# A change to a kernel

A Trainium2 kernel in raw Bass. Each change is traced through the code before it is run; then its result is given, and at the end why.

## The inputs

From the reference program:

~~~python
kernel_name = 'mk_xattn_ffn_d1_seqx_r4_040e11'
~~~

The reference program's inputs, by name, type and shape:

~~~text
x: float32 [128, 128, 256]
ctx_1024: float32 [128, 128, 256]
L0_xattn_Wq: float32 [256, 256]
L0_xattn_bq: float32 [256]
L0_xattn_Wk: float32 [256, 256]
L0_xattn_bk: float32 [256]
L0_xattn_Wv: float32 [256, 256]
L0_xattn_bv: float32 [256]
L0_xattn_Wo: float32 [256, 256]
L0_xattn_bo: float32 [256]
L0_ffn_router_w: float32 [32, 256]
L0_ffn_router_b: float32 [32]
L0_ffn_weights1: float32 [32, 256, 64]
L0_ffn_bias1: float32 [32, 64]
L0_ffn_weights2: float32 [32, 64, 256]
L0_ffn_bias2: float32 [32, 256]
~~~

## The kernel

This version passes the check below. Parts that the changes do not touch are left out, as marked.

~~~python
from contextlib import ExitStack
import numpy as np
import concourse.bass as bass
from concourse import mybir
F32 = mybir.dt.float32
F32R = mybir.dt.float32r
BF16 = mybir.dt.bfloat16
I32 = mybir.dt.int32
U32 = mybir.dt.uint32
ALU = mybir.AluOpType
ACT = mybir.ActivationFunctionType
AX = mybir.AxisListType
P = 128
HD = 16
QB = 4
ROW = 260
COL_TOKEN, COL_EXPERT, COL_MEAN, COL_RSTD = 256, 257, 258, 259
NOWHERE = 1 << 30
EPS = 1e-5
RING = 20
GP = 4
W1R = 5
W1C = 192
LAG = 6
DEEP = 4
AT_ONCE = 4
FIRST_PAGES = 40
SCALE = HD ** -0.5
HI_LO = ((0, 0), (0, 1), (1, 0))
ROUND = 1.5 * 2.0 ** 30
C_IDENT, C_TRI, C_MASK, C_SEL, C_DOWN, C_TOKEN, C_ONE = 0, 128, 256, 258, 262, 294, 298
C_ALL = 299
def constants():
    c = np.zeros((P, C_ALL), np.float32)
    p = np.arange(P)
    c[:, C_IDENT:C_IDENT + P] = np.eye(P)
    c[:, C_TRI:C_TRI + P] = p[:, None] < p[None, :]
    c[:, C_MASK:C_MASK + 2] = p[:, None] // HD % 2 == np.arange(2)
    c[:, C_SEL:C_SEL + 4] = -1.0 * (p[:, None] % 32 == np.arange(4))
    c[:, C_DOWN:C_DOWN + 32] = 32 - np.arange(32)
    c[:, C_TOKEN:C_TOKEN + QB] = p[:, None] + P * np.arange(QB)
    c[64, C_ONE] = 1.0
    return c
def build(nc, x, ctxT, wq, wk, wv, wo, bq, bk, bv, bo, wr, rb, w1, w2, consts, out):
    NB = x.shape[0]
    D = x.shape[2]
    NQ = NB // QB
    E = wr.shape[2]
    HID = w2.shape[0] - 1
    TOKENS = NB * P
    PAGES = -(-(TOKENS // P + E) // RING) * RING
    x_q = x.rearrange("(q b) t d -> q t b d", b=QB)
    out_rows = out.rearrange("b t d -> (b t) d")
    pages = nc.dram_tensor("pages", (PAGES * P, ROW), F32).ap()
    page_view = pages.rearrange("(n p) c -> p n c", p=P)
    ctx = ExitStack()
    with ctx:
        def sb(name, shape, dt=F32):
            return ctx.enter_context(nc.sbuf_tensor(name, [P] + shape, dt))
        def ps(name):
            return ctx.enter_context(nc.psum_tensor(name, [P, 512], F32))
        def sem(name):
            return ctx.enter_context(nc.semaphore(name))
        cst = sb("cst", [C_ALL])
        wqkv = sb("wqkv", [3, 2, 2, D], F32R)
        wo_s = sb("wo_s", [2, D])
        wr_s = sb("wr_s", [2, E])
        bq_s, bk_s = sb("bq_s", [2]), sb("bk_s", [2])
# ... lines 69 to 77 left out
        xn, xn2 = sb("xn", [QB, D]), sb("xn2", [QB, D])
        xnT = sb("xnT", [2, 2, QB * P], F32R)
        xn2T = sb("xn2T", [2, QB * P])
        cT = sb("cT", [2, QB * P])
        cHi, cLo = sb("cHi", [2, 2, QB * P], F32R), sb("cLo", [2, 2, QB * P], F32R)
        qk = sb("qk", [6144])
        qM = qk[:, 0:4096].rearrange("p (a m c t) -> p a m c t", a=2, m=2, c=2)
        kT = qk[:, 4096:6144].rearrange("p (a c t) -> p a c t", a=2, c=2)
        qMh = qM.bitcast(BF16).rearrange("p a m c (t w) -> p a m c t w", w=2)[:, :, :, :, :, 1]
        kTh = kT.bitcast(BF16).rearrange("p a c (t w) -> p a c t w", w=2)[:, :, :, :, 1]
        arena = sb("arena", [8192])
        pt = arena[:, 0:4096].rearrange("p (a g i k) -> p a g i k", a=2, g=4, i=4)
        vs = arena[:, 4096:8192].rearrange("p (a u h d) -> p a u h d", a=2, u=QB, h=16)
        wraw = arena[:, 0:6 * D].rearrange("p (w i d) -> p w i d", w=3, i=2)
        mx, mxT = sb("mx", [P], BF16), sb("mxT", [P], BF16)
        tr, inv, nrm, aT = sb("tr", [512]), sb("inv", [16]), sb("nrm", [2 * P]), sb("aT", [2, P])
# ... lines 94 to 118 left out
        w1p = cT[:, :, :].rearrange("p c t -> p (c t)")[:, 0:W1R * W1C].rearrange("p (n c) -> p n c", c=W1C)
        sc = [ps(f"sc{g}") for g in range(4)]
        mb = [ps("m0"), ps("m1")]
        pA, pB = ps("pA"), ps("pB")
        m1h = mb[1][:, :].bitcast(BF16)
        names = """ld_c0 ld_c1 ld_cst ld_wk ld_wq ld_wv ld_b ld_wo ld_wr ld_w1 ld_w2 fill fill0 fill1 fill2 fill3
          pool_init dve_init cst_ready mask_ready wk_hi wq_hi wv_hi wk_lo wq_lo wv_lo w2_zero ex_init
          bvT_done bvT_out bo_done bo_out rbT_done rbp_out rb4_out
          S_done T_done PV_done O_done V_done proj_done mxT_done xnT_done xn2T_done lg_done lgT_done rk_done
          exp_out V_out proj_out xnT_out xn2T_out lgs_out rk_out xn_out xn2_out
          max_out mxT_out tr_out inv_out nrm_out aT_out x2_out sq_out stat1_out agg1_out xnTl_out
# ... lines 130 to 134 left out
          scattered table_in page_in0 page_in1 page_in2 page_in3 page_in4 wrote0 wrote1 wrote2 wrote3 wrote4
          w1_out pn_out pT_done h_done y_done pT_out h_out po_out""".split()
        names += [f"ld_x{k}_{u}" for k in range(4) for u in range(QB)]
        S = {n: sem(n) for n in names}
        def after(eng, name, per, q, k):
            eng.wait_ge(S[name], q * per + k + 1)
        block = ctx.enter_context(nc.Block())
        def live(q):
            return 0 <= q < NQ
        def back(s, u, n):
            d, v = divmod(u - n, QB)
            return s + d, v
        def chunk_of(s, u):
            return (s + 2, 0) if u == 3 else (s + 1, u + 1)
        @block.sync
        def _(sp):
            def load_x(q, u):
                sp.dma_start(xs[:, q % 4, u], x[q * QB + u]).then_inc(S[f"ld_x{q % 4}_{u}"], 16)
            def load_ctx(q, c):
                if q >= 1:
                    after(sp, "ctx_out", 1, q - 1, 0)
                sp.dma_start(cT[:, c], ctxT[q, :, c]).then_inc(S[f"ld_c{c}"], 16)
            for u in range(QB):
                load_x(0, u)
            sp.dma_start(cst[:, :], consts).then_inc(S["ld_cst"], 16)
            load_ctx(0, 0)
            load_ctx(0, 1)
            sp.dma_start(wraw[:, 1], wk).then_inc(S["ld_wk"], 16)
            sp.dma_start(wraw[:, 0], wq).then_inc(S["ld_wq"], 16)
            sp.dma_start(wraw[:, 2], wv).then_inc(S["ld_wv"], 16)
            for dst, src in ((bq_s[:, :], bq), (bk_s[:, :], bk), (bv_s[:, :], bv), (bo_s[:, :], bo), (rb_s[:, :], rb)):
                sp.dma_start(dst, src).then_inc(S["ld_b"], 16)
            sp.dma_start(wo_s[:, :, :], wo).then_inc(S["ld_wo"], 16)
            for u in range(QB):
                load_x(1, u)
            sp.dma_start(wr_s[:, :, :], wr).then_inc(S["ld_wr"], 16)
            load_ctx(1, 0)
            load_ctx(1, 1)
            for u in range(QB):
                load_x(2, u)
            load_ctx(2, 0)
            load_ctx(2, 1)
            for u in range(QB):
                load_x(3, u)
            sp.wait_ge(S["pool_init"], 6)
            sp.dma_start(page_view[:, 0:FIRST_PAGES, :],
                         empty[:, :].unsqueeze(1).to_broadcast([P, FIRST_PAGES, ROW])).then_inc(S["fill"], 16)
            load_ctx(3, 0)
            load_ctx(3, 1)
            for q in range(NQ):
                for u in range(QB):
                    after(sp, "x2_out", 4, q, u)
                    if live(q + 4):
                        load_x(q + 4, u)
                    n = FIRST_PAGES + 4 * q + u
                    if n < PAGES:
                        sp.dma_start(page_view[:, n, :], empty[:, :]).then_inc(S[f"fill{q % 4}"], 16)
                    if u == 3 and live(q + 4):
                        load_ctx(q + 4, 0)
                    if u == 0 and q >= 1 and live(q + 3):
                        load_ctx(q + 3, 1)
                if q == 1:
                    sp.dma_start(w2s[64:P, :, :], empty[64:P, 0:D].unsqueeze(1).to_broadcast([64, E, D])).then_inc(S["w2_zero"], 16)
                if q == 5:
                    sp.wait_ge(S["w2_zero"], 16)
                    sp.dma_start(w2s[0:HID + 1, :, :], w2).then_inc(S["ld_w2"], 16)
            after(sp, "T_done", 16, NQ - 1, 15)
            sp.dma_start(w1s, w1).then_inc(S["ld_w1"], 16)
            sp.wait_ge(S["scattered"], 64 * NQ)
            with nc.allow_non_contiguous_dma(reason="one word of each page"):
                sp.dma_start(table, pages.rearrange("(n p) c -> n p c", p=P)[:, 0, COL_EXPERT:COL_EXPERT + 1]
                             .rearrange("n c -> c n").bitcast(I32)).then_inc(S["table_in"], 16)
            for n in range(0, PAGES, GP):
                g = n % RING // GP
                if n >= RING:
                    sp.wait_ge(S[f"wrote{g}"], n // RING * (16 * GP))
                sp.dma_start(pr[:, g * GP:(g + 1) * GP, :], page_view[:, n:n + GP, :]).then_inc(S[f"page_in{g}"], 16)
            for g in range(RING // GP):
                sp.wait_ge(S[f"wrote{g}"], 16 * GP * (PAGES // RING))
        @block.gpsimd
        def _(pool):
# ... lines 216 to 227 left out
            def rstd1(q):
                r, m, g = rs1[:, q % 2, :], nm1[:, q % 2, :], ag1[:, q % 2]
                after(pool, "agg1_out", 4, q, 3)
                if q >= 2:
                    after(pool, "xn_out", 2, q - 2, 1)
                pool.tensor_scalar(r, g[:, :, 1], EPS, None, ALU.add).then_inc(S["var1_out"], 1)
                after(pool, "var1_out", 1, q, 0)
                pool.tensor_tensor(r, r, half[:, :], ALU.pow).then_inc(S["pow1_out"], 1)
                after(pool, "pow1_out", 1, q, 0)
                pool.tensor_tensor(m, g[:, :, 0], r, ALU.mult).then_inc(S["mr1_out"], 1)
                after(pool, "mr1_out", 1, q, 0)
                pool.tensor_scalar(m, m, -1.0, None, ALU.mult).then_inc(S["rstd1_out"], 1)
# ... lines 240 to 253 left out
            def add_bo(q):
                if q == 0:
                    pool.wait_ge(S["bo_out"], 1)
                after(pool, "xn_out", 2, q, 1)
                pool.tensor_tensor(xs[:, q % 4], xs[:, q % 4], bo_s[:, :].unsqueeze(1).to_broadcast([P, QB, D]),
                                   ALU.add).then_inc(S["xb_out"], 1)
            def split(q):
                for c in range(2):
                    pool.wait_ge(S[f"ld_c{c}"], q * 16 + 16)
                if q >= 2:
                    after(pool, "V_done", 4, q - 2, 3)
                pool.tensor_copy(cHi[:, q % 2], cT[:, :, :]).then_inc(S["ctx_hi"], 1)
                after(pool, "ctx_hi", 1, q, 0)
                pool.tensor_tensor(cLo[:, q % 2], cT[:, :, :], cHi[:, q % 2].bitcast(F32), ALU.subtract).then_inc(S["ctx_out"], 1)
            def meta(q):
                if q == 0:
                    pool.wait_ge(S["ld_cst"], 16)
                    pool.tensor_copy(tok[:, :], cst[:, C_TOKEN:C_TOKEN + QB]).then_inc(S["tok_out"], 1)
                after(pool, "idx_out", 1, q, 0)
                pool.tensor_scalar(expert[:, :], idx[:, :], -1.0, float(E), ALU.mult, ALU.add).then_inc(S["expert_out"], 1)
                after(pool, "tok_out", 1, q, 0)
                pool.tensor_copy(row[:, q % 4, :, COL_TOKEN].bitcast(I32), tok[:, :])
                after(pool, "expert_out", 1, q, 0)
                pool.tensor_copy(row[:, q % 4, :, COL_EXPERT].bitcast(I32), expert[:, :]).then_inc(S["meta_out"], 1)
                pool.tensor_scalar(tok[:, :], tok[:, :], float(QB * P), None, ALU.add).then_inc(S["tok_out"], 1)
            def each(t):
                return t[:, :].unsqueeze(1).to_broadcast([P, QB, E])
            def fresh_pages(q):
                after(pool, "rk_out", 1, q, 0)
# ... lines 283 to 324 left out
                after(pool, "slot_int", 1, q, 0)
                after(pool, "meta_out", 1, q, 0)
                for u in range(QB):
                    pool.indirect_dma_start(
                        pages, bass.IndirectOffsetOnAxis(slot_i[:, u:u + 1], 0), row[:, q % 4, u, :], None,
                        bounds_check=last_slot, oob_is_err=False).then_inc(S["scattered"], 16)
            rstd1(0)
            split(0)
            split(1)
            for s in range(-1, NQ + 3):
                if live(s - 1):
                    rstd2(s - 1, 0)
                if live(s - 3):
                    place(s - 3)
                if live(s + 2):
                    rstd1(s + 2)
                if s >= 0 and live(s + 2):
                    split(s + 2)
                if live(s - 1):
                    rstd2(s - 1, 1)
# ... lines 345 to 355 left out
                    out_rows, bass.IndirectOffsetOnAxis(pr[:, r, COL_TOKEN:COL_TOKEN + 1].bitcast(U32), 0),
                    pr[:, r, 0:D], None, bounds_check=last_token, oob_is_err=False).then_inc(S[f"wrote{r // GP}"], 16)
        @block.scalar
        def _(act):
            act.wait_ge(S["ld_wk"], 16)
            act.activation(wqkv[:, 1, 0], wraw[:, 1], ACT.Copy).then_inc(S["wk_hi"], 1)
            act.wait_ge(S["ld_wq"], 16)
            act.activation(wqkv[:, 0, 0], wraw[:, 0], ACT.Copy, scale=SCALE).then_inc(S["wq_hi"], 1)
            act.wait_ge(S["ld_wv"], 16)
            act.activation(wqkv[:, 2, 0], wraw[:, 2], ACT.Copy).then_inc(S["wv_hi"], 1)
            def norm1(q, u):
                after(act, "rstd1_out", 1, q, 0)
                ins = act.activation(xn[:, u, :], xs[:, q % 4, u, :], ACT.Identity,
                                     scale=rs1[:, q % 2, u:u + 1], bias=nm1[:, q % 2, u:u + 1])
                if u % 2:
                    ins.then_inc(S["xn_out"], 1)
            def norm2(q, u):
                after(act, "rstd2_out", 2, q, u // 2)
                if u == 0:
                    after(act, "sq_out", 4, q, 2)
                ins = act.activation(xn2[:, u, :], row[:, q % 4, u, 0:D], ACT.Identity,
                                     scale=row[:, q % 4, u, COL_RSTD:COL_RSTD + 1],
                                     bias=row[:, q % 4, u, COL_MEAN:COL_MEAN + 1])
                if u % 2:
                    ins.then_inc(S["xn2_out"], 1)
            def squares(q, u):
                after(act, "x2_out", 4, q, u)
                act.activation(xn2[:, 2 * (u // 3), :], row[:, q % 4, u, 0:D], ACT.Square, scale=D ** -0.5,
                               accum_out=row[:, q % 4, u, COL_RSTD:COL_RSTD + 1]).then_inc(S["sq_out"], 1)
            def xnT_copy(q, h):
                after(act, "xnT_done", 2, q, h)
                act.activation(xnT[:, 0, :, 2 * P * h:2 * P * (h + 1)], pA[:, :].rearrange("p (c t) -> p c t", c=2),
                               ACT.Copy).then_inc(S["xnT_out"], 1)
            def xn2T_copy(q, h):
                after(act, "xn2T_done", 2, q, h)
                act.activation(xn2T[:, :, 2 * P * h:2 * P * (h + 1)], pA[:, :].rearrange("p (c t) -> p c t", c=2),
                               ACT.Copy).then_inc(S["xn2T_out"], 1)
            def exps(q, u):
                for g in range(4):
                    after(act, "T_done", 16, q, 4 * u + g)
                    act.activation(pt[:, u % 2, g].rearrange("p i k -> p (i k)"), sc[g][:, :], ACT.Exp).then_inc(S["exp_out"], 1)
            def v_copy(q, u):
                after(act, "V_done", 4, q, u)
                act.activation(vs[:, q % 2, u, :, 0:HD], sc[0][:, 0:D].rearrange("p (h d) -> p h d", d=HD),
                               ACT.Copy).then_inc(S["V_out"], 1)
            def proj_copy(q, n):
                after(act, "proj_done", 4, q, n)
                c = n % 2
                if n < 2:
                    ins = act.activation(kT[:, q % 2, c], pA[:, :], ACT.Identity, bias=bk_s[:, c:c + 1])
                else:
                    for m in range(2):
                        ins = act.activation(qM[:, q % 2, m, c], pA[:, :], ACT.Identity,
                                             scale=cst[:, C_MASK + m:C_MASK + m + 1], bias=bqm[:, m, c:c + 1])
                ins.then_inc(S["proj_out"], 1)
            def logits_copy(q):
                after(act, "lg_done", 1, q, 0)
                act.activation(lgs[:, :], sc[1][:, 0:P], ACT.Identity, bias=rbp[:, 0:1]).then_inc(S["lgs_out"], 1)
            def logits_across(q):
                after(act, "lgT_done", 1, q, 0)
                if q >= 1:
                    after(act, "eq_out", 1, q - 1, 0)
                act.activation(lg[:, :, :].rearrange("p u e -> p (u e)"), sc[1][:, 0:P], ACT.Copy).then_inc(S["lg_out"], 1)
            def rank_copy(q):
                after(act, "rk_done", 1, q, 0)
                if q >= 1:
                    after(act, "own_slots", 1, q - 1, 0)
                act.activation(rks[:, :], sc[1][:, 0:(QB + 1) * E], ACT.Copy).then_inc(S["rk_out"], 1)
            act.wait_ge(S["ld_b"], 80)
            for s in range(-2, NQ + 2):
                for u in range(QB):
                    if u < 2 and live(s + 1):
                        xnT_copy(s + 1, u)
                    if u >= 2 and live(s - 1):
                        xn2T_copy(s - 1, u - 2)
                    q2, u2 = back(s, u, 2)
                    if u == 0 and live(s + 1):
                        norm1(s + 1, 2)
                    if u in (1, 2) and live(s - 1):
                        norm2(s - 1, u)
                    if u == 3 and live(s + 2):
                        norm1(s + 2, 0)
                    if live(q2):
                        squares(q2, u2)
                    if live(s):
                        exps(s, u)
                    if live(s + 1):
                        v_copy(s + 1, u)
                    if u == 3 and live(s - 1):
                        if s == 1:
                            act.wait_ge(S["rbp_out"], 1)
                        logits_copy(s - 1)
                    if u == 0 and live(s - 2):
                        logits_across(s - 2)
                    if u == 2 and live(s - 2):
                        rank_copy(s - 2)
                    if u == 0 and live(s + 1):
                        norm1(s + 1, 3)
                    if u == 2 and live(s - 1):
                        norm2(s - 1, 3)
                    if u == 3 and live(s + 2):
                        norm1(s + 2, 1)
                    q, n = chunk_of(s, u)
                    if live(q):
                        if q == 0 and n == 2:
                            act.wait_ge(S["mask_ready"], 1)
                        proj_copy(q, n)
                    if u == 0 and live(s - 1):
                        norm2(s - 1, 0)
            def pnT_copy(n):
                after(act, "pT_done", 1, n, 0)
                act.activation(pnT[:, n % DEEP, :], sc[n % 2][:, 0:256], ACT.Copy).then_inc(S["pT_out"], 1)
            def h_copy(n):
                after(act, "h_done", 1, n, 0)
                act.activation(hT[0:HID, n % DEEP, :], sc[2 + n % 2][0:HID, 0:P], ACT.Relu,
                               bias=w1p[0:HID, n % W1R, 2 * HID:2 * HID + 1]).then_inc(S["h_out"], 1)
            for n in range(PAGES + 2):
                if n < PAGES:
# ... lines 474 to 477 left out
        def _(dve):
# ... lines 479 to 482 left out
            def own(name, value, ins):
                ins.then_inc(S[name], 1)
                dve.wait_ge(S[name], value)
            def stats1(q, batches):
                if batches[0] == 0 and q >= 2:
                    after(dve, "rstd1_out", 1, q - 2, 0)
                if q >= 1:
                    after(dve, "agg1_out", 4, q - 1, batches[-1])
                for u in batches:
                    dve.wait_ge(S[f"ld_x{q % 4}_{u}"], q // 4 * 16 + 16)
                    dve.bn_stats(st1[:, u, :], xs[:, q % 4, u, :]).then_inc(S["stat1_out"], 1)
                for u in batches:
                    after(dve, "stat1_out", 4, q, u)
                    dve.bn_aggr(ag1[:, q % 2, u, :], st1[:, u, :]).then_inc(S["agg1_out"], 1)
            def maxima(q, u, half_):
                after(dve, "S_done", 8, q, 2 * u + half_)
                for i in range(2):
                    g = 2 * half_ + i
                    ins = dve.tensor_reduce(mx[:, 32 * g:32 * g + 4], mb[i][:, :].rearrange("p (h k) -> p h k", h=4), AX.X, ALU.max)
                ins.then_inc(S["max_out"], 1)
            def residual(q, u):
                after(dve, "O_done", 4, q, u)
                if u == 0:
                    after(dve, "xb_out", 1, q, 0)
                    if q >= 4:
                        after(dve, "scattered", 64, q - 4, 63)
                dve.scalar_tensor_tensor(row[:, q % 4, u, 0:D], pB[:, 0:D], 1.0, xs[:, q % 4, u, :], ALU.mult, ALU.add,
                                         accum_out=row[:, q % 4, u, COL_MEAN:COL_MEAN + 1]).then_inc(S["x2_out"], 1)
            def mxT_copy(q, u):
                after(dve, "mxT_done", 4, q, u)
                dve.tensor_copy(mxT[:, :], m1h[:, 0:P]).then_inc(S["mxT_out"], 1)
            def xnT_lo(q, h):
                after(dve, "xnT_out", 2, q, h)
                hi, lo = (xnT[:, n, :, 2 * P * h:2 * P * (h + 1)] for n in range(2))
                dve.tensor_tensor(lo, pA[:, :].rearrange("p (c t) -> p c t", c=2), hi.bitcast(F32),
                                  ALU.subtract).then_inc(S["xnTl_out"], 1)
            def normalise(q, u):
                after(dve, "PV_done", 4, q, u)
                dve.transpose(tr[:, :], pB[:, :]).then_inc(S["tr_out"], 1)
                after(dve, "tr_out", 4, q, u)
                dve.reciprocal(inv[:, :], tr[:, :].rearrange("p (k r) -> p k r", r=32)[:, :, HD]).then_inc(S["inv_out"], 1)
                after(dve, "inv_out", 4, q, u)
                dve.tensor_tensor(nrm[:, :].rearrange("p (k m d) -> p m k d", m=2, d=HD),
                                  tr[:, :].rearrange("p (m k r) -> p m k r", m=2, r=32)[:, :, :, 0:HD],
                                  inv[:, :].rearrange("p (m k) -> p m k", m=2).unsqueeze(3).to_broadcast([P, 2, 8, HD]),
                                  ALU.mult).then_inc(S["nrm_out"], 1)
                after(dve, "nrm_out", 4, q, u)
                dve.transpose(aT[:, :, :].rearrange("p c t -> p (c t)"), nrm[:, :]).then_inc(S["aT_out"], 1)
            def over_e(t):
                return t[:, :].unsqueeze(2).to_broadcast([P, QB, E])
            def best(q):
                after(dve, "lg_out", 1, q, 0)
                own("top_out", q + 1, dve.tensor_reduce(top[:, :], lg[:, :, :], AX.X, ALU.max))
                dve.tensor_tensor(eq[:, :, :], lg[:, :, :], over_e(top), ALU.is_equal).then_inc(S["eq_out"], 1)
            def choose(q):
                down = cst[:, C_DOWN:C_DOWN + E].unsqueeze(1).to_broadcast([P, QB, E])
                after(dve, "eq_out", 1, q, 0)
                own("pick_out", q + 1, dve.tensor_tensor(eq[:, :, :], eq[:, :, :], down, ALU.mult))
                if q >= 1:
                    after(dve, "expert_out", 1, q - 1, 0)
                own("idx_out", q + 1, dve.tensor_reduce(idx[:, :], eq[:, :, :], AX.X, ALU.max))
                if q >= 1:
                    after(dve, "own_slots", 1, q - 1, 0)
                dve.tensor_tensor(hot[:, :, :], down, over_e(idx), ALU.is_equal).then_inc(S["hot_out"], 1)
            def scan(q):
                after(dve, "fresh_out", 1, q, 0)
                dve.tensor_tensor_scan(run[:, q % 2, :], fresh[:, :], zer[:, :], run[:, 1 - q % 2, E - 1:E],
                                       ALU.add, ALU.add).then_inc(S["scan_out"], 1)
            def slot_sum(q):
                after(dve, "own_slots", 1, q, 0)
                if q >= 1:
                    after(dve, "slot_int", 1, q - 1, 0)
                dve.tensor_reduce(slot[:, :], t1[:, :, :], AX.X, ALU.add).then_inc(S["slot_out"], 1)
            def low(w):
                dve.wait_ge(S[("wq_hi", "wk_hi", "wv_hi")[w]], 1)
                dve.scalar_tensor_tensor(wqkv[:, w, 1], wraw[:, w], SCALE if w == 0 else 1.0, wqkv[:, w, 0].bitcast(F32),
                                         ALU.mult, ALU.subtract).then_inc(S[("wq_lo", "wk_lo", "wv_lo")[w]], 1)
            def biases():
                dve.wait_ge(S["ld_b"], 16 * 5)
                for m in range(2):
                    ins = dve.tensor_scalar(bqm[:, m, :], bq_s[:, :], cst[:, C_MASK + m:C_MASK + m + 1], SCALE, ALU.mult, ALU.mult)
                ins.then_inc(S["mask_ready"], 1)
                dve.tensor_copy(rb4[:, :, :], rb_s[:, :].unsqueeze(1).to_broadcast([P, QB, E])).then_inc(S["rb4_out"], 1)
                dve.wait_ge(S["bvT_done"], 1)
                dve.tensor_copy(bvT[:, :, :].rearrange("p c t -> p (c t)"), pB[:, 0:2 * P]).then_inc(S["bvT_out"], 1)
                dve.wait_ge(S["rbT_done"], 1)
                dve.tensor_copy(rbp[:, :], sc[3][:, 0:1]).then_inc(S["rbp_out"], 1)
                dve.wait_ge(S["bo_done"], 1)
                dve.tensor_tensor(bo_s[:, :], bo_s[:, :], pB[:, 0:D], ALU.add).then_inc(S["bo_out"], 1)
            stats1(0, (0, 1, 2, 3))
            dve.wait_ge(S["ld_cst"], 16)
            dve.tensor_copy(ident_b[:, :], cst[:, C_IDENT:C_IDENT + P])
            dve.tensor_copy(tri_b[:, :], cst[:, C_TRI:C_TRI + P])
            dve.tensor_copy(sel_b[:, :, :], cst[:, C_SEL:C_SEL + 4].unsqueeze(2).to_broadcast([P, 4, P])).then_inc(S["cst_ready"], 1)
            low(1)
            low(0)
            low(2)
            for s in range(-2, NQ + 3):
                for u in range(QB):
                    q1, u1 = back(s, u, 1)
                    q2, u2 = back(s, u, 2)
                    qn, un = back(s, u, -1)
                    if live(s):
                        maxima(s, u, 1)
                    if live(q2):
                        residual(q2, u2)
                    if live(s):
                        mxT_copy(s, u)
                    if u < 2 and live(s + 1):
                        xnT_lo(s + 1, u)
                    if s == -1 and u == 0:
                        biases()
                    if live(q1):
                        normalise(q1, u1)
                    if live(qn):
                        maxima(qn, un, 0)
                    if u == 0:
                        if live(s + 3):
                            stats1(s + 3, (0,))
                        if live(s - 3):
                            slot_sum(s - 3)
                    if u == 1 and live(s - 2):
                        best(s - 2)
# ... lines 606 to 613 left out
            def page_norm(n, e):
                r = n % RING
                if n >= W1R:
                    after(dve, "h_out", 1, n - W1R, 0)
                dve.tensor_copy(w1p[:, n % W1R, 0:2 * HID + 1], w1s[:, bass.ds(e, 1), :].rearrange("p e h -> p (e h)")).then_inc(S["w1_out"], 1)
                if r % GP == 0:
                    dve.wait_ge(S[f"page_in{r // GP}"], n // RING * 16 + 16)
                if n >= DEEP:
                    after(dve, "pT_done", 1, n - DEEP, 0)
                dve.tensor_scalar(pn[:, n % DEEP, :], pr[:, r, 0:D], pr[:, r, COL_RSTD:COL_RSTD + 1],
                                  pr[:, r, COL_MEAN:COL_MEAN + 1], ALU.mult, ALU.add).then_inc(S["pn_out"], 1)
            def page_out(n):
                r = n % RING
                after(dve, "y_done", 1, n, 0)
                dve.scalar_tensor_tensor(pr[:, r, 0:D], mid[n % 4][:, 0:D], 0.0, pr[:, r, 0:D], ALU.max, ALU.add).then_inc(S["po_out"], 1)
            mid = [mb[0], mb[1], pA, pB]
            after(dve, "ctx_out", 1, NQ - 1, 0)
            dve.memset(w1p[:, :, 2 * HID + 1:W1C], 0.0)
# ... lines 632 to 640 left out
                if n >= LAG:
                    page_out(n - LAG)
        @block.tensor
        def _(pe):
            ident = cst[:, C_IDENT:C_IDENT + P]
            def transposes(q, h, src, name):
                for c in range(2):
                    for v in range(2):
                        ins = pe.transpose(pA[:, (2 * c + v) * P:(2 * c + v + 1) * P], src[:, 2 * h + v, c * P:(c + 1) * P], ident)
                ins.then_inc(S[name], 1)
            def project(q, n):
                c = n % 2
                w = 1 if n < 2 else 0
                for i in range(2):
                    for a, b in HI_LO:
                        src = (cHi, cLo)[b][:, q % 2] if n < 2 else xnT[:, b]
                        ins = pe.matmul(pA[:, :], wqkv[:, w, a, i, c * P:(c + 1) * P], src[:, i, :],
                                        start=(i == 0 and (a, b) == HI_LO[0]), stop=(i == 1 and (a, b) == HI_LO[-1]))
                ins.then_inc(S["proj_done"], 1)
            def values(q, u):
                for i in range(2):
                    for a, b in HI_LO:
                        ins = pe.matmul(sc[0][:, 0:D], (cHi, cLo)[a][:, q % 2, i, u * P:(u + 1) * P], wqkv[:, 2, b, i, :],
                                        start=(i == 0 and (a, b) == HI_LO[0]), stop=(i == 1 and (a, b) == HI_LO[-1]))
                ins.then_inc(S["V_done"], 1)
            def scores_for_max(q, u, half_):
                for j in range(4):
                    for i in range(2):
                        g, m, c = 2 * half_ + i, j // 2, j % 2
                        rows = slice(32 * g, 32 * g + 32)
                        ins = pe.matmul(mb[i][:, j * P:(j + 1) * P], qMh[rows, q % 2, m, c, u * P:(u + 1) * P],
                                        kTh[rows, q % 2, c, u * P:(u + 1) * P], start=True, stop=True)
                ins.then_inc(S["S_done"], 1)
            def max_transpose(q, u):
                after(pe, "max_out", 8, q, 2 * u + 1)
                pe.transpose(m1h[:, 0:P], mx[:, :], ident_b[:, :]).then_inc(S["mxT_done"], 1)
            def scores(q, u):
                for c in range(2):
                    for g in range(4):
                        rows = slice(32 * g, 32 * g + 32)
                        dst = sc[g][:, :].rearrange("p (m c t) -> p c m t", m=2, c=2)[:, c]
                        pe.matmul(dst, kT[rows, q % 2, c, u * P:(u + 1) * P], qM[rows, q % 2, :, c, u * P:(u + 1) * P],
                                  start=(c == 0), stop=False, skip_group_check=True)
            def subtract_max(q, u):
                after(pe, "mxT_out", 4, q, u)
                for pair in ((0, 1), (2, 3)):
                    for j in range(4):
                        for g in pair:
                            rows = slice(32 * g, 32 * g + 32)
                            ins = pe.matmul(sc[g][:, j * P:(j + 1) * P], sel_b[rows, j, :], mxT[rows, :],
                                            start=False, stop=True, skip_group_check=True)
                            if j == 3:
                                ins.then_inc(S["T_done"], 1)
            def attend(q, u):
                for j in range(4):
                    for g in range(4):
                        h = 8 * (j % 2) + 2 * g + j // 2
                        ins = pe.matmul(pB[32 * g:32 * g + 32, j * P:(j + 1) * P], vs[:, q % 2, u, h, :], pt[:, u % 2, g, j, :],
                                        start=True, stop=True)
                ins.then_inc(S["PV_done"], 1)
            def project_out(q, u):
                after(pe, "aT_out", 4, q, u)
                for i in range(2):
                    ins = pe.matmul(pB[:, 0:D], aT[:, i, :], wo_s[:, i, :], start=(i == 0), stop=(i == 1))
                ins.then_inc(S["O_done"], 1)
            def logits(q):
                for i in range(2):
                    for u in range(QB):
                        ins = pe.matmul(sc[1][32 * u:32 * u + 32, 0:P], wr_s[:, i, :], xn2T[:, i, u * P:(u + 1) * P],
                                        start=(i == 0), stop=(i == 1))
                ins.then_inc(S["lg_done"], 1)
            def logits_transpose(q):
                after(pe, "lgs_out", 1, q, 0)
                pe.transpose(sc[1][:, 0:P], lgs[:, :], ident).then_inc(S["lgT_done"], 1)
            def ranks(q):
                after(pe, "hot_out", 1, q, 0)
                for v in range(QB - 1):
                    pe.matmul(sc[1][:, (v + 1) * E:QB * E], ones_b[:, :], hot[:, v:v + 1].to_broadcast([P, QB - 1 - v, E]),
                              start=(v == 0), stop=False, skip_group_check=True)
                pe.matmul(sc[1][:, 0:QB * E], tri_b[:, :], hot[:, :, :], start=False, stop=True, skip_group_check=True)
                for v in range(QB):
                    ins = pe.matmul(sc[1][:, QB * E:(QB + 1) * E], ones_b[:, :], hot[:, v], start=False, stop=(v == QB - 1),
                                    skip_group_check=True)
                ins.then_inc(S["rk_done"], 1)
            def biases():
                pe.wait_ge(S["ld_b"], 80)
                for c in range(2):
                    ins = pe.transpose(pB[:, c * P:(c + 1) * P], bv_s[:, c * P:(c + 1) * P], ident)
                ins.then_inc(S["bvT_done"], 1)
                pe.wait_ge(S["rb4_out"], 1)
                pe.transpose(sc[3][:, 0:P], rb4[:, :, :].rearrange("p u e -> p (u e)"), ident).then_inc(S["rbT_done"], 1)
                pe.wait_ge(S["ld_wo"], 16)
                pe.wait_ge(S["bvT_out"], 1)
                for i in range(2):
                    ins = pe.matmul(pB[:, 0:D], bvT[:, i, :], wo_s[:, i, :], start=(i == 0), stop=(i == 1))
                ins.then_inc(S["bo_done"], 1)
            pe.wait_ge(S["ld_cst"], 16)
            pe.wait_ge(S["cst_ready"], 1)
            pe.wait_ge(S["wk_lo"], 1)
            pe.wait_ge(S["pool_init"], 3)
            for s in range(-2, NQ + 2):
                for u in range(QB):
# ... lines 743 to 745 left out
                    pq, n = chunk_of(s, u)
                    bq_, bn = chunk_of(*back(s, u, 1))
                    if live(s):
                        if live(q1 + 1):
                            after(pe, "V_out", 4, q1 + 1, u1)
                        else:
                            after(pe, "exp_out", 16, q1, 4 * u1 + 3)
                        if u == 0 and live(s - 2):
                            after(pe, "lgs_out", 1, s - 2, 0)
                        if u == 1 and live(s - 2):
                            after(pe, "lg_out", 1, s - 2, 0)
                        if u == 3 and live(s - 2):
                            after(pe, "rk_out", 1, s - 2, 0)
                        scores(s, u)
                    if u < 2 and live(s + 1):
                        if live(bq_):
                            after(pe, "proj_out", 4, bq_, bn)
                        after(pe, "xn_out", 2, s + 1, u)
                        transposes(s + 1, u, xn, "xnT_done")
                    if u >= 2 and live(s - 1):
                        if live(bq_):
                            after(pe, "proj_out", 4, bq_, bn)
                        after(pe, "xn2_out", 2, s - 1, u - 2)
                        transposes(s - 1, u - 2, xn2, "xn2T_done")
                    if s == -1 and u == 0:
                        biases()
                    if live(s):
                        max_transpose(s, u)
                    if live(q1):
                        if live(q2):
                            after(pe, "x2_out", 4, q2, u2)
                        if not live(s):
# ... lines 778 to 787 left out
                    if live(pq):
                        if u < 2 and live(s + 1):
                            after(pe, "xnT_out", 2, s + 1, u)
                            after(pe, "xnTl_out", 2, s + 1, u)
                        if u >= 2 and live(s - 1):
                            after(pe, "xn2T_out", 2, s - 1, u - 2)
                        elif u == 2:
                            after(pe, "proj_out", 4, bq_, bn)
                        if n == 0:
                            after(pe, "ctx_out", 1, pq, 0)
                        if pq == 0 and n == 2:
                            pe.wait_ge(S["wq_lo"], 1)
                        project(pq, n)
                    if live(s + 1):
                        if live(s):
                            after(pe, "exp_out", 16, s, 4 * u)
                        elif u:
                            after(pe, "V_out", 4, s + 1, u - 1)
                        else:
                            pe.wait_ge(S["wv_lo"], 1)
                        values(s + 1, u)
# ... lines 809 to 828 left out
            def page_transpose(n):
                if n >= 2:
                    after(pe, "pT_out", 1, n - 2, 0)
                after(pe, "pn_out", 1, n, 0)
                for c in range(2):
                    ins = pe.transpose(sc[n % 2][:, c * P:(c + 1) * P], pn[:, n % DEEP, c * P:(c + 1) * P], ident)
                ins.then_inc(S["pT_done"], 1)
            def page_first(n):
                after(pe, "w1_out", 1, n, 0)
                after(pe, "pT_out", 1, n, 0)
                if n >= 2:
                    after(pe, "h_out", 1, n - 2, 0)
                for i in range(2):
                    ins = pe.matmul(sc[2 + n % 2][:, 0:P], w1p[:, n % W1R, i * HID:i * HID + P],
                                    pnT[:, n % DEEP, i * P:(i + 1) * P], start=(i == 0), stop=(i == 1))
                ins.then_inc(S["h_done"], 1)
            def page_second(n, e):
                if n >= 4:
                    after(pe, "po_out", 1, n - 4, 0)
                after(pe, "h_out", 1, n, 0)
                pe.matmul(mid[n % 4][:, 0:D], hT[:, n % DEEP, :], w2s[:, bass.ds(e, 1), :].rearrange("p e d -> p (e d)"),
                          start=True, stop=True).then_inc(S["y_done"], 1)
            mid = [mb[0], mb[1], pA, pB]
            pe.wait_ge(S["ex_init"], 1)
            pe.wait_ge(S["ld_w2"], 16)
# ... lines 854 to 863 left out
def kernel(**inputs):
# ... lines 865 to 869 left out
    def columns(w):
        return w.T.reshape(d // P, P, -1).transpose(1, 0, 2)
    def per_feature(v):
        return v.reshape(d // P, P).T
    def on_all(v):
        return np.broadcast_to(v, (P,) + v.shape)
# ... lines 876 to 892 left out
    args = [nc.dram_tensor(k, v.shape, mybir.dt.from_np(v.dtype), kind="ExternalInput").ap() for k, v in arrays.items()]
    args.append(nc.dram_tensor("out", x.shape, F32, kind="ExternalOutput").ap())
# ... lines 895 to 898 left out
~~~

## The check

Each version is built for the chip and then run in the instruction-level simulator with its race detector on. The run must end, and the outputs must be finite and agree with the reference within bounds. A version can fail by a data race, a semaphore race, a deadlock, NaN or inf, wrong values, a read of memory that it has not written, or a refusal by the build. The simulator fills memory that was never written with NaN and refuses most reads of bytes that still belong to an earlier tile.

## Change 1, to the kernel above

~~~diff
--- before.py
+++ after.py
@@ -144,6 +144,10 @@
         def back(s, u, n):
             d, v = divmod(u - n, QB)
             return s + d, v
+        def proj_bank(q, n):
+            return (pA, pB, mb[0], mb[1])[n] if q == 0 else pA
+        def xnT_bank(q, h):
+            return sc[2 + h] if q == 0 else pA
         def chunk_of(s, u):
             return (s + 2, 0) if u == 3 else (s + 1, u + 1)
         @block.sync
@@ -154,14 +158,14 @@
                 if q >= 1:
                     after(sp, "ctx_out", 1, q - 1, 0)
                 sp.dma_start(cT[:, c], ctxT[q, :, c]).then_inc(S[f"ld_c{c}"], 16)
+            load_ctx(0, 0)
+            load_ctx(0, 1)
+            sp.dma_start(wraw[:, 1], wk).then_inc(S["ld_wk"], 16)
             for u in range(QB):
                 load_x(0, u)
             sp.dma_start(cst[:, :], consts).then_inc(S["ld_cst"], 16)
-            load_ctx(0, 0)
-            load_ctx(0, 1)
-            sp.dma_start(wraw[:, 1], wk).then_inc(S["ld_wk"], 16)
+            sp.dma_start(wraw[:, 2], wv).then_inc(S["ld_wv"], 16)
             sp.dma_start(wraw[:, 0], wq).then_inc(S["ld_wq"], 16)
-            sp.dma_start(wraw[:, 2], wv).then_inc(S["ld_wv"], 16)
             for dst, src in ((bq_s[:, :], bq), (bk_s[:, :], bk), (bv_s[:, :], bv), (bo_s[:, :], bo), (rb_s[:, :], rb)):
                 sp.dma_start(dst, src).then_inc(S["ld_b"], 16)
             sp.dma_start(wo_s[:, :, :], wo).then_inc(S["ld_wo"], 16)
@@ -328,8 +332,8 @@
                     pool.indirect_dma_start(
                         pages, bass.IndirectOffsetOnAxis(slot_i[:, u:u + 1], 0), row[:, q % 4, u, :], None,
                         bounds_check=last_slot, oob_is_err=False).then_inc(S["scattered"], 16)
+            split(0)
             rstd1(0)
-            split(0)
             split(1)
             for s in range(-1, NQ + 3):
                 if live(s - 1):
@@ -359,10 +363,10 @@
         def _(act):
             act.wait_ge(S["ld_wk"], 16)
             act.activation(wqkv[:, 1, 0], wraw[:, 1], ACT.Copy).then_inc(S["wk_hi"], 1)
+            act.wait_ge(S["ld_wv"], 16)
+            act.activation(wqkv[:, 2, 0], wraw[:, 2], ACT.Copy).then_inc(S["wv_hi"], 1)
             act.wait_ge(S["ld_wq"], 16)
             act.activation(wqkv[:, 0, 0], wraw[:, 0], ACT.Copy, scale=SCALE).then_inc(S["wq_hi"], 1)
-            act.wait_ge(S["ld_wv"], 16)
-            act.activation(wqkv[:, 2, 0], wraw[:, 2], ACT.Copy).then_inc(S["wv_hi"], 1)
             def norm1(q, u):
                 after(act, "rstd1_out", 1, q, 0)
                 ins = act.activation(xn[:, u, :], xs[:, q % 4, u, :], ACT.Identity,
@@ -384,7 +388,7 @@
                                accum_out=row[:, q % 4, u, COL_RSTD:COL_RSTD + 1]).then_inc(S["sq_out"], 1)
             def xnT_copy(q, h):
                 after(act, "xnT_done", 2, q, h)
-                act.activation(xnT[:, 0, :, 2 * P * h:2 * P * (h + 1)], pA[:, :].rearrange("p (c t) -> p c t", c=2),
+                act.activation(xnT[:, 0, :, 2 * P * h:2 * P * (h + 1)], xnT_bank(q, h)[:, :].rearrange("p (c t) -> p c t", c=2),
                                ACT.Copy).then_inc(S["xnT_out"], 1)
             def xn2T_copy(q, h):
                 after(act, "xn2T_done", 2, q, h)
@@ -402,10 +406,10 @@
                 after(act, "proj_done", 4, q, n)
                 c = n % 2
                 if n < 2:
-                    ins = act.activation(kT[:, q % 2, c], pA[:, :], ACT.Identity, bias=bk_s[:, c:c + 1])
+                    ins = act.activation(kT[:, q % 2, c], proj_bank(q, n)[:, :], ACT.Identity, bias=bk_s[:, c:c + 1])
                 else:
                     for m in range(2):
-                        ins = act.activation(qM[:, q % 2, m, c], pA[:, :], ACT.Identity,
+                        ins = act.activation(qM[:, q % 2, m, c], proj_bank(q, n)[:, :], ACT.Identity,
                                              scale=cst[:, C_MASK + m:C_MASK + m + 1], bias=bqm[:, m, c:c + 1])
                 ins.then_inc(S["proj_out"], 1)
             def logits_copy(q):
@@ -429,11 +433,14 @@
                     if u >= 2 and live(s - 1):
                         xn2T_copy(s - 1, u - 2)
                     q2, u2 = back(s, u, 2)
-                    if u == 0 and live(s + 1):
+                    if s == -2 and u == 2:
+                        for v in range(QB):
+                            norm1(0, v)
+                    if u == 0 and s >= 0 and live(s + 1):
                         norm1(s + 1, 2)
                     if u in (1, 2) and live(s - 1):
                         norm2(s - 1, u)
-                    if u == 3 and live(s + 2):
+                    if u == 3 and s >= -1 and live(s + 2):
                         norm1(s + 2, 0)
                     if live(q2):
                         squares(q2, u2)
@@ -449,11 +456,11 @@
                         logits_across(s - 2)
                     if u == 2 and live(s - 2):
                         rank_copy(s - 2)
-                    if u == 0 and live(s + 1):
+                    if u == 0 and s >= 0 and live(s + 1):
                         norm1(s + 1, 3)
                     if u == 2 and live(s - 1):
                         norm2(s - 1, 3)
-                    if u == 3 and live(s + 2):
+                    if u == 3 and s >= -1 and live(s + 2):
                         norm1(s + 2, 1)
                     q, n = chunk_of(s, u)
                     if live(q):
@@ -514,7 +521,7 @@
             def xnT_lo(q, h):
                 after(dve, "xnT_out", 2, q, h)
                 hi, lo = (xnT[:, n, :, 2 * P * h:2 * P * (h + 1)] for n in range(2))
-                dve.tensor_tensor(lo, pA[:, :].rearrange("p (c t) -> p c t", c=2), hi.bitcast(F32),
+                dve.tensor_tensor(lo, xnT_bank(q, h)[:, :].rearrange("p (c t) -> p c t", c=2), hi.bitcast(F32),
                                   ALU.subtract).then_inc(S["xnTl_out"], 1)
             def normalise(q, u):
                 after(dve, "PV_done", 4, q, u)
@@ -557,16 +564,18 @@
                 dve.wait_ge(S[("wq_hi", "wk_hi", "wv_hi")[w]], 1)
                 dve.scalar_tensor_tensor(wqkv[:, w, 1], wraw[:, w], SCALE if w == 0 else 1.0, wqkv[:, w, 0].bitcast(F32),
                                          ALU.mult, ALU.subtract).then_inc(S[("wq_lo", "wk_lo", "wv_lo")[w]], 1)
-            def biases():
+            def query_masks():
                 dve.wait_ge(S["ld_b"], 16 * 5)
                 for m in range(2):
                     ins = dve.tensor_scalar(bqm[:, m, :], bq_s[:, :], cst[:, C_MASK + m:C_MASK + m + 1], SCALE, ALU.mult, ALU.mult)
                 ins.then_inc(S["mask_ready"], 1)
                 dve.tensor_copy(rb4[:, :, :], rb_s[:, :].unsqueeze(1).to_broadcast([P, QB, E])).then_inc(S["rb4_out"], 1)
+            def biases():
                 dve.wait_ge(S["bvT_done"], 1)
                 dve.tensor_copy(bvT[:, :, :].rearrange("p c t -> p (c t)"), pB[:, 0:2 * P]).then_inc(S["bvT_out"], 1)
                 dve.wait_ge(S["rbT_done"], 1)
                 dve.tensor_copy(rbp[:, :], sc[3][:, 0:1]).then_inc(S["rbp_out"], 1)
+            def output_bias():
                 dve.wait_ge(S["bo_done"], 1)
                 dve.tensor_tensor(bo_s[:, :], bo_s[:, :], pB[:, 0:D], ALU.add).then_inc(S["bo_out"], 1)
             stats1(0, (0, 1, 2, 3))
@@ -575,8 +584,9 @@
             dve.tensor_copy(tri_b[:, :], cst[:, C_TRI:C_TRI + P])
             dve.tensor_copy(sel_b[:, :, :], cst[:, C_SEL:C_SEL + 4].unsqueeze(2).to_broadcast([P, 4, P])).then_inc(S["cst_ready"], 1)
             low(1)
+            low(2)
             low(0)
-            low(2)
+            query_masks()
             for s in range(-2, NQ + 3):
                 for u in range(QB):
                     q1, u1 = back(s, u, 1)
@@ -590,12 +600,14 @@
                         mxT_copy(s, u)
                     if u < 2 and live(s + 1):
                         xnT_lo(s + 1, u)
-                    if s == -1 and u == 0:
-                        biases()
+                    if s == 0 and u == 0:
+                        output_bias()
                     if live(q1):
                         normalise(q1, u1)
                     if live(qn):
                         maxima(qn, un, 0)
+                    if s == -1 and u == 3:
+                        biases()
                     if u == 0:
                         if live(s + 3):
                             stats1(s + 3, (0,))
@@ -644,9 +656,10 @@
         def _(pe):
             ident = cst[:, C_IDENT:C_IDENT + P]
             def transposes(q, h, src, name):
+                bank = xnT_bank(q, h) if name == "xnT_done" else pA
                 for c in range(2):
                     for v in range(2):
-                        ins = pe.transpose(pA[:, (2 * c + v) * P:(2 * c + v + 1) * P], src[:, 2 * h + v, c * P:(c + 1) * P], ident)
+                        ins = pe.transpose(bank[:, (2 * c + v) * P:(2 * c + v + 1) * P], src[:, 2 * h + v, c * P:(c + 1) * P], ident)
                 ins.then_inc(S[name], 1)
             def project(q, n):
                 c = n % 2
@@ -654,7 +667,7 @@
                 for i in range(2):
                     for a, b in HI_LO:
                         src = (cHi, cLo)[b][:, q % 2] if n < 2 else xnT[:, b]
-                        ins = pe.matmul(pA[:, :], wqkv[:, w, a, i, c * P:(c + 1) * P], src[:, i, :],
+                        ins = pe.matmul(proj_bank(q, n)[:, :], wqkv[:, w, a, i, c * P:(c + 1) * P], src[:, i, :],
                                         start=(i == 0 and (a, b) == HI_LO[0]), stop=(i == 1 and (a, b) == HI_LO[-1]))
                 ins.then_inc(S["proj_done"], 1)
             def values(q, u):
@@ -729,6 +742,7 @@
                 ins.then_inc(S["bvT_done"], 1)
                 pe.wait_ge(S["rb4_out"], 1)
                 pe.transpose(sc[3][:, 0:P], rb4[:, :, :].rearrange("p u e -> p (u e)"), ident).then_inc(S["rbT_done"], 1)
+            def output_bias():
                 pe.wait_ge(S["ld_wo"], 16)
                 pe.wait_ge(S["bvT_out"], 1)
                 for i in range(2):
@@ -758,7 +772,7 @@
                             after(pe, "rk_out", 1, s - 2, 0)
                         scores(s, u)
                     if u < 2 and live(s + 1):
-                        if live(bq_):
+                        if live(bq_) and s >= 0:
                             after(pe, "proj_out", 4, bq_, bn)
                         after(pe, "xn_out", 2, s + 1, u)
                         transposes(s + 1, u, xn, "xnT_done")
@@ -767,8 +781,8 @@
                             after(pe, "proj_out", 4, bq_, bn)
                         after(pe, "xn2_out", 2, s - 1, u - 2)
                         transposes(s - 1, u - 2, xn2, "xn2T_done")
-                    if s == -1 and u == 0:
-                        biases()
+                    if s == 0 and u == 0:
+                        output_bias()
                     if live(s):
                         max_transpose(s, u)
                     if live(q1):
@@ -791,13 +805,15 @@
                             after(pe, "xnTl_out", 2, s + 1, u)
                         if u >= 2 and live(s - 1):
                             after(pe, "xn2T_out", 2, s - 1, u - 2)
-                        elif u == 2:
+                        elif u == 2 and s >= 0:
                             after(pe, "proj_out", 4, bq_, bn)
                         if n == 0:
                             after(pe, "ctx_out", 1, pq, 0)
                         if pq == 0 and n == 2:
                             pe.wait_ge(S["wq_lo"], 1)
                         project(pq, n)
+                    if s == -1 and u == 3:
+                        biases()
                     if live(s + 1):
                         if live(s):
                             after(pe, "exp_out", 16, s, 4 * u)
~~~

### Trace

**Step 1, inventory in diff order.**
- New helpers: `proj_bank` sends projections 0..3 of q=0 to pA, pB, mb[0], mb[1]. `xnT_bank` sends transposes of q=0 to sc[2], sc[3].
- Sync: the first loads are reordered (ctx, wk, x, cst, wv, wq).
- Pool: `split(0)` goes before `rstd1(0)`.
- Scalar: wv_hi goes before wq_hi. `xnT_copy` and `proj_copy` read the new banks. All four `norm1(0, v)` move to s=-2, u=2; the other norm1 calls get s guards.
- Vector: `xnT_lo` reads the new bank. `biases` is split into `query_masks` (before the loop), `biases` (s=-1, u=3, after `maxima`) and `output_bias` (s=0, u=0). low(2) goes before low(0).
- Tensor: `transposes` and `project` write the new banks. Two `proj_out` waits are dropped for s<0. `biases` moves to s=-1, u=3 after `project`, and `output_bias` to s=0, u=0.

**Step 2, loads and splits.** Each reordered load keeps its own semaphore, or the shared `ld_b`, waited for at 80. `split(0)` waits for ld_c0 and ld_c1 at 16, and `rstd1(0)` for agg1_out at 4; neither needs the other. Does low(0) being last expose `wraw`, which is arena[0:1536], to `pt`? PE waits for wq_lo before `project(0,2)` and for wv_lo before `values(0,0)`. exps(0,0) needs T_done from later PE work, so the arena is free by then.

**Step 3, norm1 counts.** For q=0 the calls are v=0..3 at s=-2, u=2, and xn_out reaches 2. For q=1, norm1(1,0) and norm1(1,1) run at s=-1, u=3, and norm1(1,2) and norm1(1,3) at s=0, u=0, so xn_out reaches 4. Every later q follows the same pattern, each call once. Can norm1(1,0) overwrite xn before the transposes of q=0? Scalar has already run `xnT_copy(0,1)`, which waits for xnT_done at 2. That is ordered.

**Step 4, project banks for q=0.** PE at s=-2, u=3: project(0,0) to pA. At s=-1: u=0 (0,1) to pB; u=1 (0,2) to mb[0]; u=2 (0,3) to mb[1]; u=3 project(1,0) to pA again. Has proj_copy(0,0) finished reading pA by then? values(0,2) at u=2 waits for V_out at 2, from v_copy(0,1) in Scalar's u=1. Scalar is strict FIFO, and proj_copy(0,0) and proj_copy(0,1) are both earlier. That covers pA, and pB for the transposes of `biases()` too.

Does project(0,2) see all of xnT? At u=1 PE waits for xnT_out at 2 and xnTl_out at 2, so yes. The dropped waits guarded only reuse of pA, which these writes no longer touch.

The first score matmuls into mb[0] and mb[1] sit in left-out lines. They read qM, so they need the copies of (0,2) and (0,3); the exact wait is not printed, and no fault is charged there.

**Step 5, transposes in sc[2] and sc[3].** transposes(0,0) writes sc[2] and transposes(0,1) sc[3]. Scalar reads after xnT_done, and Vector after xnT_out, so the two readers do not collide. PE has xnTl_out at 2 before project(0,2), and the rb4 transpose into sc[3] comes later, at u=3. The old contents of sc[3] are free.

**Step 6, deadlock around the moved biases.** At s=-1, u=3 Vector runs maxima(0,0,0) and then waits for bvT_done. PE issues project(1,0), needing ctx_out at 2 from `split(1)`, then the bias transposes. rb4_out comes from `query_masks`, before the loop. At s=0, u=0 Vector takes maxima(0,0,1), mxT_copy(0,0), xnT_lo(1,0) and `output_bias`. PE runs scores(0,0) and transposes(1,0), then `output_bias`, with bvT_out already coming. Pool's `add_bo(0)` waits for bo_out; its call site is left out, but the first user of xb_out is residual(0,0) at s=0, u=2, after bo_out. No cycle shows.

**Step 7, pB after output_bias.** Vector reads pB into bo_s at s=0, u=0. At s=0, u=1 attend(0,0) may write pB. Before it, max_transpose(0,1) waits for max_out at 4, given by maxima(0,1,1), which follows `output_bias` on Vector. The wait for S_done inside maxima does not weaken that order. Closed.

**Step 8, the read of sc[3] by rbp.** Vector's `biases()` runs:
- wait bvT_done, copy pB to bvT, increment bvT_out;
- wait rbT_done, `dve.tensor_copy(rbp[:, :], sc[3][:, 0:1]).then_inc(S["rbp_out"], 1)`.

Which PE wait follows that read before sc[3] is next written? The next write is `scores(0,0)` at s=0, u=0: g runs over 0..3, and `start=(c == 0)` writes columns of sc[3] that include column 0.

Between the rb4 transpose and it, PE's printed waits are V_out at 3 before values(0,3), then at s=0, u=0 `after(pe, "V_out", 4, q1 + 1, u1)` with q1=-1, u1=3, so V_out at 4. The s-2 waits are off. V_out comes from Scalar. v_copy(0,3) waits for V_done, from PE. Scalar waits for rbp_out only at s==1.

**Step 9, indirect orders.** Could Scalar or another engine pass on the Vector order? norm1(1,*) needs rstd1_out at 2, from stats1(1), not from `biases()`, and is issued after v_copy(0,3) anyway. max_out at 1 is maxima(0,0,0), which Vector issues before `biases()`. max_out at 2 is maxima(0,0,1), which needs Vector past `biases()`, but PE waits for it in max_transpose(0,0), after scores(0,0). The bvT_out wait moved into PE's `output_bias`, which is after scores(0,0), and bvT_out is incremented before the rbp copy.

Lines 809 to 828 are left out; no Vector result produced after the rbp copy is visible that they would need before scores(0,0). In the earlier version the rbp copy came before xnT_lo(0,1), whose xnTl_out at 2 PE waits for at s=-1, u=1. Moving `biases()` to u=3 removed that cover.

**Step 10, consequence.** The read of sc[3] by Vector and the write by TensorE touch the same bank with no ordering edge. The Trainium skill's PSUM page says such simultaneous access by two engines is a `PSUM_COLLISION`, and asks for a semaphore guard per bank. If timing is kind the rbp value is still right, yet the race detector has an unordered pair.

**Step 11, forecast.** Other moved accesses close on printed lines, apart from the left-out score wait. The sc[3] pair exists on every schedule, at the start of s=0, before any output. The forecast is a data race between the rbp copy and scores(0,0).

Verdict before the run: it fails with a data race (chance of passing: 10 in 100).

### Result

The version failed with a data race.

~~~text
PsumBankConflict: PSUM bank conflict (core 0): PE WRITE(sc3) and the earlier DVE READ(sc3) both use PSUM bank 3, partitions 0-31, and nothing orders them: the earlier instruction is DVE instruction #40 and engine PE is only synchronized with DVE instructions through #38.
Prior Instruction I-7540 : DVE TensorCopy wait:S[rbT_done]>=1 out=[dt.float32@rbp_set:[[1, 128], [1, 1]]] in=[dt.float32@sc3_set:[[512, 128], [1, 1]]]  update:S[rbp_out]++1
Current Instruction I-14698 :  PE Matmult out=[dt.float32@sc3_set:[[512, 128], [256, 2], [1, 128]]] in=[dt.float32@qk_set+589824:[[6144, 32], [1024, 2], [1, 128]], dt.float32@qk_set+593920:[[6144, 32], [1, 128]]] start_tensor_calc=True stop_tensor_calc=False tile_size=(32, 128) tile_position=(96, 0) 
~~~

## Trying a fix

Step 8 found this fault: DVE #40 (I-7540) is the `rbp` copy reading `sc3`, and PE I-14698 is the g=3 matmul of `scores(0,0)`. PE is synchronized with DVE only through #38. The missing edge is a PE wait for `rbp_out` at 1 before that first score write.

~~~diff
--- before.py
+++ after.py
@@ -771,4 +771,6 @@
                         if u == 3 and live(s - 2):
                             after(pe, "rk_out", 1, s - 2, 0)
+                        if s == 0 and u == 0:
+                            pe.wait_ge(S["rbp_out"], 1)
                         scores(s, u)
                     if u < 2 and live(s + 1):
~~~

`rbp_out` is raised once, when the `sc[3]` read completes, so a wait at 1 orders every later score write after it. Both transposes that DVE needs are issued by PE at s=-1, u=3, before the wait, so no cycle appears. `output_bias` already waits for `bvT_out`, and `max_out` at 4 covers its `pB` read before `attend(0,0)`. The main risk left is the unprinted wait between the `mb` projection copies and the first score matmuls. Chance of passing: 88 in 100.

The patched version passed the check.

The pass confirms that the wait orders the `rbp` copy before `scores(0,0)`; the patched version was not run on a chip. The patch cures the fault and gives up the overlap of that copy with the first score matmuls, those into `sc[0]` to `sc[2]` included, though only `sc[3]` needs the wait. The forecast's "Both transposes that DVE needs" miscounts: DVE needs three, two for `bvT_done` and one for `rbT_done`.

## Why change 1 failed

The deciding rule is in the Trainium skill's PSUM page: two engines on one bank and quadrant at once raise `PSUM_COLLISION`, and colliding reads return wrong data. Before the change, PE's wait for `xnTl_out` at 2 protected the read, by Vector's queue order. A chip is exposed too, and a late copy would read scores instead of the router bias. Whether the two overlap in time there is not run.

The trace in hindsight. The forecast was right. Step 8 decided it, and step 9 named the lost cover.

One false statement is in step 9: norm1(1,*) "is issued after v_copy(0,3) anyway". At s=-1, u=3 Scalar issues `norm1(1,0)` before `v_copy(0,3)`; only `norm1(1,1)` and the later two follow. The finding survives, since the message shows that no such path orders the `rbp` copy for PE.

Step 4 left the first-score wait open, step 6 the call site of `add_bo`, and step 9 the lines 809 to 828; all rested on left-out lines. The conflict message settles the last, and the patched version's pass found no fault in the first two.

To carry over. When a block that reads a PSUM bank is moved later on its engine, find the wait on the writing engine that used to cover that read by queue order, and check that a wait still covers it before the bank's next write.
